# A change to a kernel

A Trainium2 kernel in raw Bass. Each change is traced through the code before it is run; then its result is given, and at the end why.

## The inputs

From the reference program:

~~~python
kernel_name = 'mk_vit_tower_cls_d1_tok_img1024_r4_669928'
~~~

The reference program's inputs, by name, type and shape:

~~~text
x: float32 [32, 256, 256, 1]
cls_tok: float32 [1, 1, 256]
L0_tok_Wa: float32 [1024, 1]
L0_tok_ba: float32 [1]
L0_tok_Wd1: float32 [3072, 3]
L0_tok_bd1: float32 [3]
L0_tok_Wd2: float32 [12288, 3]
L0_tok_bd2: float32 [3]
L0_tok_Wd3: float32 [49152, 3]
L0_tok_bd3: float32 [3]
L0_attn_R: float32 [256, 256]
L0_ffn_gate_w: float32 [8, 256]
L0_ffn_ln_gamma: float32 [256]
L0_ffn_ln_beta: float32 [256]
L0_ffn_fc1s: float32 [8, 1024, 256]
L0_ffn_b1s: float32 [8, 1024]
L0_ffn_fc2s: float32 [8, 256, 1024]
L0_ffn_b2s: float32 [8, 256]
~~~

## The kernel

This version passes the check below. Parts that the changes do not touch are left out, as marked.

~~~python
from contextlib import ExitStack
import concourse.bass as bass
from concourse import mybir
ALU = mybir.AluOpType
ACT = mybir.ActivationFunctionType
AX_X = mybir.AxisListType.X
F32 = mybir.dt.float32
F32R = mybir.dt.float32r
BF16 = mybir.dt.bfloat16
F16 = mybir.dt.float16
I32 = mybir.dt.int32
P = 128
NB = 32
NH = 2
D = 256
NT = 257
NE = 8
# ... lines 18 to 21 left out
DG = D + NE
# ... lines 23 to 26 left out
EPS = 1e-5
# ... lines 28 to 39 left out
def build_program(nc, x, cls_tok, Wa, ba, Wd1, bd1, Wd2, bd2, Wd3, bd3, R, gate_w, gate_wT, gamma, beta,
                  fc1T, b1, fc2T, b2, b2T, const, out, debug=None):
    ctx = ExitStack()
    with ctx:
        def sb(name, shape, dt=F32):
            return ctx.enter_context(nc.sbuf_tensor(name, shape, dt))
        def sem(name):
            return ctx.enter_context(nc.semaphore(name))
        rows = nc.dram_tensor("rows", [NB * NT, DG], F32).ap()
        out_rows = out.rearrange("b t d -> (b t) d")
        bank = [ctx.enter_context(nc.psum_tensor(f"bank{i}", [P, 512], F32)) for i in range(8)]
        Zb, Hb, Tb, Rb, Sb, Pb, Ab0, Ab1 = bank
# ... lines 52 to 56 left out
        C = sb("C", [P, NCONST])
        def cst(name):
            return C[:, CONST[name][0]:CONST[name][1]]
        ident = cst("ident")
# ... lines 61 to 67 stand in the diff
        b2c = sb("b2c", [P, NE, 2])
        bandb = sb("bandb", [NB, NJ])
        mhalf = sb("mhalf", [P, 6])
        GL = sb("GL", [P, NB, NH, NE])
        GM = sb("GM", [P, NB, NH, NE])
# ... lines 73 to 75 left out
        V = sb("V", [P, 2, NT])
        ge = sb("ge", [P, 2, NT])
        eq = sb("eq", [P, 2, NT])
        sc = sb("sc", [P, 2, NT])
        one = sb("one", [P, NT])
# ... lines 81 to 115 left out
        def sb(name, shape, dt=F32):
            return phase.enter_context(nc.sbuf_tensor(name, shape, dt))
# ... lines 118 to 121 left out
        def cut(n):
            a[0] += n
            assert a[0] <= 10816, a[0]
            return ARENA[:, a[0] - n:a[0]]
        WP = cut(NH * D * NJ).rearrange("p (h c j) -> p h c j", h=NH, c=D)
        bsum = [{lv: cut((D >> lv) * 3) for lv in (1, 2, 3)} for _ in range(NH)]
        band = {lv: cut(3 * (D >> lv) * 3).rearrange("p (k m) -> p k m", k=3) for lv in (1, 2, 3)}
        bandA = cut(32)
        Xc = [cut(NH * D).rearrange("p (h c) -> p h c", h=NH) for _ in range(2)]
        L1 = cut(NH * 128).rearrange("p (h c) -> p h c", h=NH)
        L2 = cut(NH * 64).rearrange("p (h c) -> p h c", h=NH)
        late, a[0] = a[0], 0
        Zw = cut(NH * D).rearrange("p (h c) -> p h c", h=NH)
        I2 = cut(NH * 64).rearrange("p (h c) -> p h c", h=NH)
# ... lines 136 to 142 stand in the diff
        a[0] = late
        Pr = [cut(388) for _ in range(2)]
        hc = [sb(f"hc{i}", [P, NH, D]) for i in range(4)]
# ... lines 146 to 151 stand in the diff
        ST = [sb(f"ST{i}", [P, 16]) for i in range(2)]
        A6 = sb("A6", [P, 6])
        N6 = [sb(f"N6{i}", [P, 6]) for i in range(2)]
        O1 = [sb(f"O1{i}", [P, 2]) for i in range(2)]
        nmx = [sb(f"nmx{i}", [P, 2]) for i in range(2)]
        rsm = [sb(f"rsm{i}", [P, 2]) for i in range(2)]
        W8 = sb("W8", [P, NB, 8])
        TUG = sb("TUG", [P, NB, NH, NE])
        TEG = sb("TEG", [P, NB, NH, NE])
        TST = sb("TST", [P, NB + 4, 16])
# ... lines 162 to 168 left out
        CX = sb("CX", [P, DG])
        ch = sb("ch", [P, DG])
# ... lines 171 to 174 left out
        cgl = sb("cgl", [P, NE])
# ... lines 176 to 182 left out
        yT = [[ctx.enter_context(nc.sbuf_tensor(f"y{'hl'[i]}{p}", [P, 2, 384], F32R)) for i in range(2)]
              for p in range(2)]
        yr = ctx.enter_context(nc.sbuf_tensor("yr", [P, 2, 384], F32))
        oT = ctx.enter_context(nc.sbuf_tensor("oT", [P, 2, TAIL_W], F32))
# ... lines 187 to 194 stand in the diff
        s = {n: sem(n) for n in names}
        def after(eng, name, count):
            if not isinstance(count, int) or count > 0:
                eng.wait_ge(s[name], count)
        def apart(eng):
# ... lines 200 to 205 stand in the diff
                self.h = i * (UNROLL // 2) + k // 2
        HEAD, TAIL = 4, 28
        def steps(eng, emit):
            def images(i, k, bounded):
                return [Step(i, k)] + [Step(i, k + d) if not bounded or 0 <= k + d < NB else None
                                       for d in range(1, -LAG - 1, -1)]
            for k in range(HEAD):
                emit(*images(0, k, True))
            with eng.Fori(HEAD // UNROLL, TAIL // UNROLL) as i:
                for k in range(UNROLL):
                    emit(*images(i, k, False))
            for k in range(TAIL, NB + LAG):
                emit(*images(0, k, True))
# ... lines 219 to 229 left out
        CUT = {3: (11, 22, 32, 42, 52, 62, 72, 72), 2: (10, 20, 30, 40, 48, 48, 48, 48)}
# ... lines 231 to 233 left out
        def second(prev, f):
            cut = CUT[3 if prev.c < 2 else 2]
# ... lines 236 to 264 left out
        def _(sp):
            sp.dma_start(C[:, :], const).then_inc(s["ld_const"], 16)
            for lv, W in ((1, Wd3), (3, Wd1), (2, Wd2)):
                rows_ = D >> lv
                sp.dma_start(band[lv][0:rows_, :, :], W.rearrange("(k y x) j -> y k (x j)", k=3, y=rows_))\
                    .then_inc(s[f"ld_band{lv}"], 16)
            sp.dma_start(bandA[0:32, :], Wa.rearrange("(y x) j -> y (x j)", y=32)).then_inc(s["ld_band0"], 16)
            n = NB * NH * D // 4
            for q in range(4):
                sp.dma_start(BIG[:, q * n:(q + 1) * n], x[:, q * n:(q + 1) * n]).then_inc(s[f"ld_x{q}"], 16)
                if q == 0:
                    sp.dma_start(clsb[:, :], cls_tok.rearrange("a b d -> (a b) d").partition_broadcast(P)
                                 .rearrange("p a d -> p (a d)")).then_inc(s["ld_cls"], 16)
# ... lines 278 to 284 stand in the diff
            sp.dma_start(b2c[:, :, :], b2T).then_inc(s["ld_par"], 16)
            after(sp, "cls_g", 1)
            cls_out = out.rearrange("b t d -> b (t d)")[:, 0:D]
            cls_rows = rows.rearrange("(b t) d -> b (t d)", b=NB)
            sp.dma_start(cls_out, cbs[0:NB, :]).then_inc(s["cls_st"], 16)
            sp.dma_start(cls_rows[:, 0:D], cyp[0:NB, :]).then_inc(s["cls_st"], 16)
            sp.dma_start(cls_rows[:, D:DG], vcls[0:NB, :]).then_inc(s["cls_st"], 16)
            out_img = out.rearrange("b t d -> b (t d)")
            rows_img = rows.rearrange("(b t) d -> b (t d)", b=NB)
            def emit(_t, _nxt, _a, _b, _c, _d, m):
                if m:
                    dst = out_img[bass.ds(m.n, 1), D:].rearrange("b (h p d) -> p (b h) d", h=NH, p=P)
                    sp.wait_ge(s["base"], m.n + 1)
                    sp.dma_start(dst, Bs[m.p][:, :, :]).then_inc(s[f"base_st{m.p}"], 16)
                    dst = rows_img[bass.ds(m.n, 1), DG:].rearrange("b (h p d) -> p (b h) d", h=NH, p=P)[:, :, 0:D]
                    sp.wait_ge(s["yp"], m.n + 1)
                    sp.dma_start(dst, Yp[m.p][:, :, :]).then_inc(s[f"yp_st{m.p}"], 16)
# ... lines 302 to 314 left out
            sp.wait_ge(s["cls_g"], 1)
            weights(0, 0, 0)
            vt = rows_img[:, DG:].rearrange("b (h p e) -> p b h e", h=NH, p=P)[:, :, :, D:DG]
            sp.wait_ge(s["gt_v"], 2)
            for h in range(NH):
                sp.dma_start(vt[:, :, h, :], GL[:, :, h, :]).then_inc(s["vt_st"], 16)
# ... lines 321 to 327 left out
            for r in range(3):
                sp.wait_ge(s[f"scat{r}"], 16 * 3 * NE)
        @block.gpsimd
        def _(po):
            g = nc.gpsimd
            g.memset(mhalf[:, :], -0.5).then_inc(s["zero"], 1)
            g.iota(iot[:, :], [[1, KTOK]], base=0, channel_multiplier=0, allow_small_or_imprecise_dtypes=True)\
                .then_inc(s["zero"], 1)
            po.wait_ge(s["cls_d"], 1)
            po.wait_ge(s["zero"], 1)
            g.tensor_tensor(cst8[:, 3:4], cst8[:, 2:3], mhalf[:, 0:1], ALU.pow).then_inc(s["cls_p"], 1)
            po.wait_ge(s["cls_d"], 2)
            g.tensor_tensor(cpw[:, 2:4], cpw[:, 0:2], mhalf[:, 0:2], ALU.pow).then_inc(s["cls_p"], 1)
            def columns(m):
                after(po, "xc", m.n)
                after(po, "z_done", m.n - 1)
                xv = XS[:, :, :, bass.ds(m.n, 1), :].rearrange("p h g b c -> p h g (b c)")
                x0, x1 = xv[:, :, :, 0::2], xv[:, :, :, 1::2]
                dst = Xc[m.p]
                g.tensor_tensor(L1.rearrange("p h (g c) -> p h g c", c=CG // 2), x0, x1, ALU.add).then_inc(s["xc_l"], 1)
                g.tensor_tensor(dst[:, :, 128:256].rearrange("p h (g c) -> p h g c", c=CG // 2), x0, x1, ALU.subtract)
                po.wait_ge(s["xc_l"], m.n * 2 + 1)
                g.tensor_tensor(L2[:, :, :], L1[:, :, 0::2], L1[:, :, 1::2], ALU.add).then_inc(s["xc_l"], 1)
                g.tensor_tensor(dst[:, :, 64:128], L1[:, :, 0::2], L1[:, :, 1::2], ALU.subtract)
# ... lines 352 to 367 stand in the diff
            steps(po, emit)
            def low(eh, q, layer):
                hi, lo = (w1s, w2s)[layer][eh]
                po.wait_ge(s["whi"], q * 2 + layer + 1)
                g.tensor_tensor(lo[:, :, :].rearrange("p a b -> p (a b)"), raw[:, :],
                                hi[:, :, :].rearrange("p a b -> p (a b)"), ALU.subtract).then_inc(s["wlo"], 1)
            low(0, 0, 0)
            low(0, 0, 1)
            tok = bass.IndirectOffsetOnAxis
            def gather(job):
                eh = job.eh
                for t, m in enumerate(SLOTS):
                    po.wait_ge(s["ixd"], job.q * 9 + t + 1)
                    apart(po)
# ... lines 382 to 384 left out
                if not isinstance(job.q, int) or job.q > 1:
                    for r in range(3):
                        po.wait_ge(s[f"scat{r}"], (job.q - 1) * 48)
# ... lines 388 to 390 left out
            def scatter(job):
                for t in range(job.t0, job.t1):
                    m = SLOTS[t]
                    po.wait_ge(s["omul"], job.q * 9 + t + 1)
                    if t == 0:
                        po.wait_ge(s["idc"], job.q + 1)
# ... lines 397 to 402 left out
            po.wait_ge(s["cls_st"], 48)
            for q in range(2):
                po.wait_ge(s[f"base_st{q}"], 16 * NB // 2)
                po.wait_ge(s[f"yp_st{q}"], 16 * NB // 2)
            po.wait_ge(s["vt_st"], 32)
            gather(Job(0, 0))
            def emit(prev, cur, nxt, _tiles):
                if nxt and cur.q_next and cur.c != 1:
                    low(1 - cur.eh, cur.q + 1, cur.c // 2)
                if prev:
                    scatter(prev)
                if cur and cur.c == 0 and cur.q_next:
                    gather(Job(cur.el, cur.eh * 3 + 3))
            jobs(po, emit)
        @block.scalar
        def _(act):
# ... lines 419 to 423 left out
            A = nc.scalar
            for h in range(NH):
                for n, levels in enumerate(((1, 3), (2,))):
                    act.wait_ge(s["rep"], 2 * h + n + 1)
                    for lv in levels:
                        last = A.activation(bsum[h][lv], RB[h][lv][1], ACT.Copy)
                    last.then_inc(s["wp_v"], 1)
            act.wait_ge(s["cls_d"], 3)
            A.activation(cgl[:, :], cgl[:, :], ACT.Tanh).then_inc(s["cls_a"], 1)
            act.wait_ge(s["z_c"], 3)
            A.activation(z2[:, 1:NJ], z2[:, 1:NJ], ACT.Exp)
            A.activation(z2[:, 0:1], zz[:, 0:1], ACT.Exp, scale=-1.0).then_inc(s["z_e"], 1)
            def emit(t, _nxt, _a, b, c, d, m):
                if d:
                    after(act, "pt", d.n - 1)
# ... lines 439 to 447 stand in the diff
                    act.wait_ge(s["et"], c.n + 1)
                    A.activation(ET[c.p][:, :, 1:NT], Tb[:, :].rearrange("p (c t) -> p c t", c=2), ACT.Copy)\
                        .then_inc(s["et_ev"], 1)
                if d:
                    after(act, "av", d.n - 1)
                    act.wait_ge(s["pt"], d.n + 1)
                    A.activation(PTS[d.p][:, :], Pb[:, 0:384], ACT.Copy).then_inc(s["pt_ev"], 1)
                if b:
                    after(act, "h1", b.n - 3)
                    act.wait_ge(s["st0_b"], b.n + 1)
# ... lines 458 to 464 stand in the diff
                    act.wait_ge(s["nrm"], t.n + 1)
                    for h in range(NH):
                        last = A.activation(Ex[b.r][:, h, 0:D], Hb[:, h * D:(h + 1) * D], ACT.Identity,
                                            bias=N6[t.p][:, h:h + 1], scale=ST[t.p][:, 8 + h:9 + h])
                    last.then_inc(s["hcE"], 1)
                if m:
                    after(act, f"yp_st{m.p}", m.h * 16)
                    act.wait_ge(s["nrm"], t.n + 1)
                    for h in range(NH):
                        last = A.activation(Yp[m.p][:, h, :], H1[m.p][:, h, :], ACT.Identity,
                                            bias=N6[t.p][:, 4 + h:5 + h], scale=ST[t.p][:, 12 + h:13 + h])
                    last.then_inc(s["yp"], 1)
                    after(act, f"base_st{m.p}", m.h * 16)
                    for h in range(NH):
                        last = A.activation(Bs[m.p][:, h, :], H1[m.p][:, h, :], ACT.Identity,
                                            bias=N6[t.p][:, 2 + h:3 + h], scale=O1[t.p][:, h:h + 1])
                    last.then_inc(s["base"], 1)
            steps(act, emit)
            def high(eh, q, layer):
                hi = (w1s, w2s)[layer][eh][0]
                act.wait_ge(s["wld"], (q * 2 + layer + 1) * 16)
                A.activation(hi[:, :, :].rearrange("p a b -> p (a b)"), raw[:, :], ACT.Copy).then_inc(s["whi"], 1)
            def high_rows(job):
                act.wait_ge(s["yr"], job.j + 1)
                after(act, "hmm", (job.j - 1) * 8)
                A.activation(yT[job.p][0][:, :, 0:job.w], yr[:, :, 0:job.w], ACT.Copy).then_inc(s["yhi"], 1)
            act.wait_ge(s["gt_c"], 6)
            A.activation(GM[:, :, :, :], GL[:, :, :, :], ACT.Tanh).then_inc(s["gt_t"], 1)
            def hidden(cur, f):
# ... lines 494 to 497 left out
                A.activation(h[:, 0:cur.w], h[:, 0:cur.w], ACT.Gelu_apprx_tanh,
                             bias=b1s[:, bass.ds(cur.e, 1), f]).then_inc(s["hact"], 1)
                act.wait_ge(s["hact"], n)
                A.activation(hT[cur.p][0][:, f, 0:cur.w], h[:, 0:cur.w], ACT.Copy).then_inc(s["hhi"], 1)
            def weighed(prev, t):
# ... lines 503 to 511 left out
                A.activation(ob[t % 3][0:m, :], src, ACT.Copy,
                             scale=yg[prev.eh][0:m, t, bass.ds(prev.e + D, 1)]).then_inc(s["omul"], 1)
            def emit(prev, cur, nxt, _tiles):
                for f in SLICES:
                    if cur:
                        hidden(cur, f)
                    if cur and cur.q_next and cur.c != 1 and f == SPLIT_AT:
                        high(1 - cur.eh, cur.q + 1, cur.c // 2)
                    if nxt and f == HIGH_AT:
                        high_rows(nxt)
                    if prev and prev.c < 2 and f in OB_AT:
                        weighed(prev, prev.t0 + OB_AT.index(f))
                    if prev and prev.c == 2 and f == OB_AT[-1]:
                        for t in range(prev.t0, prev.t1):
                            weighed(prev, t)
# ... lines 527 to 533 stand in the diff
        def _(pe):
            T = nc.tensor
            pe.wait_ge(s["ld_const"], 16)
            def repeat(lv, h, out_, k):
# ... lines 538 to 542 left out
                return T.matmul(out_, w, (bandA[src, :] if k is None else band[lv][src, k, :]), start=True, stop=True)
# ... lines 544 to 569 left out
            pe.wait_ge(s["cls_t"], 1)
            for c in range(2):
                last = T.transpose(Tb[:, c * P:(c + 1) * P], CX[:, c * P:(c + 1) * P], ident)
            last.then_inc(s["et0"], 1)
            pe.wait_ge(s["lg_r"], 1)
            T.matmul(Hb[0:NB, 0:NJ], lgr[:, :], cst("pick")[0:CG * NJ, :], start=True, stop=True).then_inc(s["z_mm"], 1)
            pe.wait_ge(s["bw_t"], 1)
            T.transpose(Hb[0:NJ, 32:32 + NB], bw[:, :], ident[0:NB, 0:NB]).then_inc(s["z_mm"], 1)
            pe.wait_ge(s["bw_c"], 1)
            for q in range(LEAF):
                last = T.matmul(Hb[:, 128 + q * NB:128 + (q + 1) * NB], cst("spread")[0:NJ, q * P:(q + 1) * P],
# ... lines 581 to 587 stand in the diff
                    pe.wait_ge(s["q"], b.n + 1)
                    T.matmul(Hb[:, :], cst("inv"), Q[b.p].rearrange("p h c -> p (h c)"), start=True, stop=True)\
                        .then_inc(s["h0"], 1)
                if c:
                    after(pe, "et_ev", c.n)
                    pe.wait_ge(s["hcE"], c.n + 1)
                    for j in range(2):
                        for h in range(NH):
                            last = T.transpose(Tb[:, j * D + h * P:j * D + (h + 1) * P],
                                               Ex[c.r][:, h, j * P:(j + 1) * P], ident)
                    last.then_inc(s["et"], 1)
                if a:
                    after(pe, "zw", a.n * 2)
                    pe.wait_ge(s["xc"], a.n + 1)
                    T.matmul(Zb[:, :], cst("fwd"), Xc[a.p].rearrange("p h c -> p (h c)"), start=True, stop=True)\
                        .then_inc(s["z_done"], 1)
                if d:
                    after(pe, "pt_ev", d.n)
                    pe.wait_ge(s["eg_ev"], d.n + 1)
                    pe.wait_ge(s["pexp"], d.n + 1)
                    for q, c0 in enumerate((1, 130, 258)):
                        last = T.transpose(Pb[:, q * P:(q + 1) * P], Pr[d.p][:, c0:c0 + P], ident)
                    last.then_inc(s["pt"], 1)
                if c:
                    after(pe, "er_ev", c.n)
                    pe.wait_ge(s["et_ev"], c.n + 1)
                    for e in range(2):
                        for j in range(2):
                            last = T.matmul(Rb[:, e * D:(e + 1) * D], Rw[:, j, e * P:(e + 1) * P],
                                            ET[c.p][:, j, 1:NT], start=(j == 0), stop=(j == 1))
                    last.then_inc(s["er"], 1)
                if d:
                    after(pe, "u", d.n)
                    pe.wait_ge(s["pt_ev"], d.n + 1)
                    T.matmul(Ab[0][:, 0:DG], PTS[d.p][:, 0:P], Ex[d.r][:, 0, :], start=True, stop=True)
                    T.matmul(Ab[1][:, 0:DG], PTS[d.p][:, P:2 * P], Ex[d.r][:, 0, :], start=True, stop=False)
# ... lines 624 to 640 stand in the diff
            steps(pe, emit)
            pe.wait_ge(s["vsp_t"], 1)
            for h in range(NH):
                for eh in range(2):
                    q = 2 * h + eh
                    last = T.transpose(bank[0][:, q * P:(q + 1) * P],
                                       GV[:, h, eh, :, :].rearrange("p e b -> p (e b)"), ident)
            last.then_inc(s["vsp"], 1)
            with pe.Fori(0, BITS // TESTS) as i:
                for u in range(TESTS):
                    pe.wait_ge(s["cn"], i * TESTS + u + 1)
                    T.matmul(bank[1][:, 0:2], sameh[:, :], cnt[:, :], start=True, stop=True).then_inc(s["thr"], 1)
            pe.wait_ge(s["tk_c"], 1)
            T.matmul(bank[2][:, 0:2], cst("same"), cgt[:, :], start=True, stop=True)
            T.matmul(bank[3][:, 0:2], cst("before"), tot[:, :], start=True, stop=True).then_inc(s["tk_mm"], 1)
            pe.wait_ge(s["tk_c"], 2)
            T.matmul(bank[4][:, 0:2], cst("before"), tot[:, :], start=True, stop=True).then_inc(s["tk_mm"], 1)
# ... lines 658 to 711 left out
            def emit(prev, cur, nxt, tiles):
                if cur:
                    if cur.c == 0:
                        pe.wait_ge(s["wlo"], cur.q * 2 + 1)
                    pe.wait_ge(s["yt"], cur.j + 1)
                for f in SLICES:
                    if cur:
                        first(cur, f)
                    if prev:
                        if prev.c == 0 and f == 0:
                            pe.wait_ge(s["wlo"], prev.q * 2 + 2)
                        for u, n in second(prev, f):
                            (token_term if prev.c < 2 else tail_term)(prev, u, n)
                        if prev.c == 2 and f == BACK_AT:
                            tail_back(prev)
                    if nxt and f == TURN_AT:
                        turn(nxt)
                    for tile in spread(tiles, f, 8):
                        place(*tile)
# ... lines 731 to 737 left out
        def _(dve):
# ... lines 739 to 770 left out
            def link(ins):
                k[0] += 1
                ins.then_inc(s["cls_t2"], 1)
                dve.wait_ge(s["cls_t2"], k[0])
# ... lines 775 to 777 left out
            v.tensor_scalar(cst8[:, 2:3], cst8[:, 1:2], EPS, None, ALU.add).then_inc(s["cls_d"], 1)
            v.tensor_reduce(sg[:, :], gwb[:, :, :], AX_X, ALU.add)
            dve.wait_ge(s["cls_p"], 1)
# ... lines 781 to 786 left out
            v.tensor_copy(junk[:, 0:1], CX[:, 0:1]).then_inc(s["cls_t"], 1)
# ... lines 788 to 793 left out
            v.tensor_scalar(cpw[:, 1:2], cst8[:, 5:6], 1.0 + EPS, EPS * EPS, ALU.mult, ALU.add).then_inc(s["cls_d"], 1)
            dve.wait_ge(s["cls_p"], 2)
# ... lines 796 to 800 left out
            v.tensor_scalar(cyp[:, :], ch[:, 0:D], cst8[:, 4:5], cpw[:, 3:4], ALU.subtract, ALU.mult)\
                .then_inc(s["cls_d"], 1)
            dve.wait_ge(s["cls_a"], 1)
            v.tensor_scalar(vcls[:, :], cgl[:, :], 1.0, 0.5, ALU.add, ALU.mult).then_inc(s["cls_g"], 1)
            dve.wait_ge(s["cls_g"], 1)
# ... lines 806 to 813 left out
            v.tensor_tensor(LM[:, :, :], Zb[0:CG * NJ, 0:NB * CG].rearrange("p (b c) -> p b c", c=CG),
                            cst("diag")[0:CG * NJ, :].unsqueeze(1).to_broadcast([CG * NJ, NB, CG]), ALU.mult)\
                .then_inc(s["lg_m"], 1)
# ... lines 817 to 825 stand in the diff
            dve.wait_ge(s["ld_bias"], 64)
            v.tensor_tensor(zz[:, :], Hb[0:NB, 0:NJ], bandb[:, :], ALU.add).then_inc(s["z_c"], 1)
            dve.wait_ge(s["z_c"], 1)
            v.tensor_reduce(mx3[:, :], zz[:, 1:NJ].rearrange("p (l j) -> p l j", j=3), AX_X, ALU.max)\
                .then_inc(s["z_c"], 1)
# ... lines 831 to 834 left out
            v.tensor_reduce(mx3[:, :], z2[:, 1:NJ].rearrange("p (l j) -> p l j", j=3), AX_X, ALU.add)
            link(v.tensor_scalar(bw[:, 0:1], z2[:, 0:1], 1.0, None, ALU.add))
            v.reciprocal(mx3[:, :], mx3[:, :])
            link(v.reciprocal(bw[:, 0:1], bw[:, 0:1]))
            v.tensor_tensor(bw[:, 1:NJ].rearrange("p (l j) -> p l j", j=3), z2[:, 1:NJ].rearrange("p (l j) -> p l j", j=3),
                            mx3[:, :].unsqueeze(2).to_broadcast([NB, 3, 3]), ALU.mult).then_inc(s["bw_t"], 1)
            dve.wait_ge(s["z_mm"], 2)
            v.tensor_copy(bwT[:, :], Hb[0:NJ, 32:32 + NB]).then_inc(s["bw_c"], 1)
            dve.wait_ge(s["w8_mm"], 1)
            for q, (c0, c1) in enumerate(((0, 1), (1, 2), (2, 4), (4, 8))):
                last = v.tensor_copy(W8[:, :, c0:c1],
# ... lines 846 to 851 stand in the diff
                if b:
                    dve.wait_ge(s["h0"], b.n + 1)
# ... lines 854 to 863 stand in the diff
                    for h in range(NH):
                        last = v.bn_aggr(st[:, 2 * h:2 + 2 * h], bn0[:, h, :])
                    last.then_inc(s["st0"], 1)
                if d:
# ... lines 868 to 881 stand in the diff
                        w = W8[:, bass.ds(a.n, 1), g0:g1].to_broadcast([P, NH, g1 - g0]).unsqueeze(3)\
                            .to_broadcast([P, NH, g1 - g0, 32])
                        v.tensor_tensor(Zw.rearrange("p h (g c) -> p h g c", g=8)[:, :, g0:g1, :],
                                        Zb[:, :].rearrange("p (h g c) -> p h g c", h=NH, g=8)[:, :, g0:g1, :], w,
                                        ALU.mult).then_inc(s["zw"], 1)
                    dve.wait_ge(s["zw"], a.n * 2 + 1)
                    lo, hi = Zw[:, :, 0:32], Zw[:, :, 32:64]
                    v.tensor_tensor(I2[:, :, 0::2], lo, hi, ALU.add)
                    v.tensor_tensor(I2[:, :, 1::2], lo, hi, ALU.subtract).then_inc(s["inv"], 1)
                    dve.wait_ge(s["zw"], a.n * 2 + 2)
                    dve.wait_ge(s["inv"], a.n * 2 + 1)
# ... lines 893 to 906 stand in the diff
                    hi = Zw[:, :, 128:256]
                    v.tensor_tensor(Q[a.p][:, :, 0::2], I1[:, :, :], hi, ALU.add)
                    v.tensor_tensor(Q[a.p][:, :, 1::2], I1[:, :, :], hi, ALU.subtract).then_inc(s["q"], 1)
                if d:
                    st_next = ST[1 - t.p]
                    dve.wait_ge(s["av"], d.n + 1)
                    for h in range(NH):
                        last = v.scalar_tensor_tensor(out=U[d.p][:, h, :], in0=CX[:, :],
                                                      scalar=Pr[d.p][:, 129 * h:129 * h + 1],
                                                      in1=Ab[h][:, 0:DG], op0=ALU.mult, op1=ALU.add)
# ... lines 917 to 919 left out
                    dve.wait_ge(s["rv"], d.n + 1)
                    for h in range(NH):
                        last = v.scalar_tensor_tensor(out=H1[d.p][:, h, :], in0=U[d.p][:, h, 0:D],
                                                      scalar=st_next[:, 14 + h:15 + h], in1=hc[d.r][:, h, :],
# ... lines 924 to 943 stand in the diff
                        last = v.bn_aggr(ST[1 - t.p][:, 4 + 2 * h:6 + 2 * h], bn1[:, h, :])
                    last.then_inc(s["st1"], 1)
            steps(dve, emit)
            dve.wait_ge(s["tab"], NB + LAG)
            dve.wait_ge(s["tug"], NB)
            dve.wait_ge(s["teg"], NB)
            sh = [P, NB, NH, NE]
            def col(a, b, step=1, late=LAG):
                return TST[:, late:late + NB, a:b:step]
            def wide(ap):
                return ap.unsqueeze(3).to_broadcast(sh)
            v.tensor_scalar(sd0[:, :, :], col(1, 4, 2, 1), EPS, None, ALU.add)
            v.tensor_tensor(dm[:, :, :], col(0, 4, 2, 1), col(4, 8, 2), ALU.subtract)
            v.tensor_tensor(GL[:, :, :, :], TUG[:, :, :, :], wide(col(14, 16)), ALU.mult).then_inc(s["gt_c"], 1)
            dve.wait_ge(s["gt_c"], 1)
            v.tensor_tensor(sd0[:, :, :], sd0[:, :, :], col(8, 10, 1, 1), ALU.mult).then_inc(s["gt_c"], 1)
# ... lines 960 to 963 left out
            v.tensor_tensor(TEG[:, :, :, :], TEG[:, :, :, :], wide(sd0[:, :, :]), ALU.mult).then_inc(s["gt_c"], 1)
            dve.wait_ge(s["gt_c"], 3)
            v.tensor_tensor(GL[:, :, :, :], GL[:, :, :, :], TEG[:, :, :, :], ALU.add).then_inc(s["gt_c"], 1)
# ... lines 967 to 969 left out
            v.tensor_tensor(GL[:, :, :, :], GL[:, :, :, :], wide(col(10, 12)), ALU.mult).then_inc(s["gt_c"], 1)
# ... lines 971 to 975 left out
            for h in range(NH):
                v.tensor_scalar(GL[:, :, h, :], GM[:, :, h, :], 1.0, 0.5, ALU.add, ALU.mult).then_inc(s["gt_v"], 1)
# ... lines 978 to 982 left out
            def test(n):
# ... lines 984 to 991 left out
                v.scalar_tensor_tensor(out=mm2[:, :], in0=bank[1][:, 0:2], scalar=KTOK - 0.5, in1=bit[:, :],
                                       op0=ALU.is_ge, op1=ALU.mult).then_inc(s["step"], 1)
                v.scalar_tensor_tensor(out=Tp[:, :], in0=bank[1][:, 0:2], scalar=KTOK - 0.5, in1=Tc[:, :],
                                       op0=ALU.is_ge, op1=ALU.mult).then_inc(s["step"], 1)
                dve.wait_ge(s["step"], n * 6 + 3)
                v.tensor_tensor(Tc[:, :], Tn[:, :], mm2[:, :], ALU.add).then_inc(s["step"], 1)
                v.tensor_scalar(bit[:, :], bit[:, :], 0.5, None, ALU.mult).then_inc(s["step"], 1)
# ... lines 999 to 1025 left out
            v.tensor_copy(tot[:, :], sc[:, :, NT - 1]).then_inc(s["tk_c"], 1)
# ... lines 1027 to 1041 left out
            def one_hot(job):
# ... lines 1043 to 1046 left out
                v.scalar_tensor_tensor(out=oh[:, :], in0=iot[:, :], scalar=finM[:, bass.ds(job.el, 1), job.eh],
                                       in1=ohu[:, :], op0=ALU.is_lt, op1=ALU.mult).then_inc(s["ohd"], 1)
            def place(job, t):
# ... lines 1050 to 1058 left out
                v.tensor_copy(SM[0:m, t, :], B[0:m, NT:NT + 3]).then_inc(s["row"], 1)
# ... lines 1060 to 1106 left out
            def emit(prev, cur, nxt, tiles):
                for f in SLICES:
                    if cur:
                        low_hidden(cur, f)
                    if prev and f in OT_AT:
                        u = OT_AT.index(f)
                        if prev.c < 2:
                            with_bias(prev, prev.t0 + u)
                        elif u < 2:
                            tail_bias(prev, u)
                    if nxt and f == TURN_AT:
                        scaled(nxt)
                    if nxt and f == LOW_AT:
# ... lines 1120 to 1126 stand in the diff
                place(Job(0, 0), t)
                if t == 5:
                    scaled(Job(0, 0))
                if t == 6:
                    low_rows(Job(0, 0))
            jobs(dve, emit)
def constants():
    import numpy as np
    c = np.zeros((P, NCONST), np.float32)
    def put(name, a):
        c[:a.shape[0], CONST[name][0]:CONST[name][1]] = a
    put("ident", np.eye(P))
    haar, scale = np.zeros((P, P)), np.zeros(P)
    level = np.zeros(P, int)
# ... lines 1141 to 1183 left out
    put("rep3", np.concatenate([q[:32, None] == 16 * h + (q[None, :] >> 3) for h in range(NH)], 1))
    return c
def kernel(x, cls_tok, L0_tok_Wa, L0_tok_ba, L0_tok_Wd1, L0_tok_bd1, L0_tok_Wd2, L0_tok_bd2, L0_tok_Wd3, L0_tok_bd3,
           L0_attn_R, L0_ffn_gate_w, L0_ffn_ln_gamma, L0_ffn_ln_beta, L0_ffn_fc1s, L0_ffn_b1s, L0_ffn_fc2s, L0_ffn_b2s):
    import numpy as np
    import concourse.bacc as bacc
    from concourse.bass_utils import run_bass_kernel_spmd
    def lay(a, *shape):
        return np.ascontiguousarray(a).reshape(shape)
    arrays = {
        "x": lay(np.asarray(x).reshape(NB, NH, P, D // CG, CG).transpose(2, 1, 3, 0, 4), P, NB * NH * D),
        "cls_tok": np.asarray(cls_tok),
        "Wa": np.asarray(L0_tok_Wa), "ba": np.asarray(L0_tok_ba),
# ... lines 1197 to 1203 stand in the diff
        "beta": lay(np.asarray(L0_ffn_ln_beta).reshape(2, P).T, P, 2),
        "fc1T": lay(np.asarray(L0_ffn_fc1s).transpose(0, 2, 1).reshape(NE, 2, P, NF).transpose(0, 2, 1, 3), NE, P, 2 * NF),
        "b1": lay(np.asarray(L0_ffn_b1s).reshape(NE, 8, P).transpose(2, 0, 1), P, NE, 8),
        "fc2T": lay(np.asarray(L0_ffn_fc2s).transpose(0, 2, 1).reshape(NE, 8, P, D).transpose(0, 2, 1, 3), NE, P, 8 * D),
        "b2": np.asarray(L0_ffn_b2s),
        "b2T": lay(np.asarray(L0_ffn_b2s).reshape(NE, 2, P).transpose(2, 0, 1), P, NE, 2),
        "const": constants(),
    }
    arrays = {k: np.ascontiguousarray(a) for k, a in arrays.items()}
# ... lines 1213 to 1215 left out
    out = nc.dram_tensor("out_0", (NB, NT, D), F32, kind="ExternalOutput").ap()
# ... lines 1217 to 1219 left out
~~~

## The check

Each version is built for the chip and then run in the instruction-level simulator with its race detector on. The run must end, and the outputs must be finite and agree with the reference within bounds. A version can fail by a data race, a semaphore race, a deadlock, NaN or inf, wrong values, a read of memory that it has not written, or a refusal by the build. The simulator fills memory that was never written with NaN and refuses most reads of bytes that still belong to an earlier tile. The race detector takes semaphore waits and drains, with what follows from them, as order. Queue order serves between TensorE's matmuls and transposes, except in the row-tile case below; on another engine it does not order a compute instruction's write after an earlier compute instruction's read, whatever the distance. It also counts as data races, when nothing orders them, two engines on one PSUM bank and 32-partition quadrant, reads included; two matmuls from different row tiles of one tiling mode into one bank and quadrant; and two Pool instructions in which different Q7 cores both read or both write the same 16 partitions, the cores being counted from each operand's start partition. A wait on an engine's compute instruction covers its earlier compute instructions. Most reads of SBUF or PSUM bytes last written under another tensor's name are refused, padding included.

## Change 1, to the kernel above

~~~diff
--- before.py
+++ after.py
@@ -61,7 +61,6 @@
         identb = sb("identb", [P, P], BF16)
         causalb = sb("causalb", [P, P], BF16)
         Rw = sb("Rw", [P, 2, D])
-        gwT = sb("gwT", [P, 2, NE])
         gam = sb("gam", [P, 2])
         bet = sb("bet", [P, 2])
         b1s = sb("b1s", [P, NE, 8])
@@ -136,7 +135,6 @@
         I1 = cut(NH * 128).rearrange("p (h c) -> p h c", h=NH)
         Q = [cut(NH * D).rearrange("p (h c) -> p h c", h=NH) for _ in range(2)]
         Ex = [cut(NH * DG).rearrange("p (h c) -> p h c", h=NH) for _ in range(4)]
-        ERT = [cut(2 * D).rearrange("p (c t) -> p c t", c=2) for _ in range(2)]
         PTS = [cut(384) for _ in range(2)]
         U = [cut(NH * DG).rearrange("p (h c) -> p h c", h=NH) for _ in range(2)]
         assert a[0] <= late - 2 * NH * D - NH * 192
@@ -146,6 +144,7 @@
         gwb = sb("gwb", [P, NE, D])
         clsb = sb("clsb", [P, D])
         ET = [sb(f"ET{i}", [P, 2, NT]) for i in range(2)]
+        GT = [sb(f"GT{i}", [P, 2, NE + NT]) for i in range(2)]
         H1 = [sb(f"H1{i}", [P, NH, D]) for i in range(2)]
         Bs = [sb(f"Bs{i}", [P, NH, D]) for i in range(2)]
         Yp = [sb(f"Yp{i}", [P, NH, D]) for i in range(2)]
@@ -187,8 +186,8 @@
         ob = [ctx.enter_context(nc.sbuf_tensor(f"ob{i}", [P, D], F32)) for i in range(3)]
         yg = [ctx.enter_context(nc.sbuf_tensor(f"yg{i}", [P, 9, DG], F32)) for i in range(2)]
         names = """ld_const ld_x0 ld_x1 ld_x2 ld_x3 ld_par ld_band0 ld_band1 ld_band2 ld_band3 ld_bias ld_cls cvt wp wp_part wp_v rep lg_mm lg_m lg_r z_mm z_c z_e bw_t bw_c w8_mm w8
-            cls_d cls_p cls_a cls_t et0 cls_st cls_g zero
-            xc xc_l z_done zw inv q h0 st0_b st0 var pow nrm hcE et et_ev er er_ev eg eg_ev sm nmax pexp pt pt_ev av u h1 rv
+            cls_d cls_p cls_a cls_t et0 et_cls g_cls cls_st cls_g zero
+            xc xc_l z_done zw inv q h0 st0_b st0 var pow nrm hcE et et_ev er er_ev eg_ev sm nmax pexp pt pt_ev av u h1 rv
             st1_b st1 tug teg base yp tab base_st0 base_st1 yp_st0 yp_st1
             gt_c gt_t gt_v vt_st vsp_t vsp thr tc cn tk_c tk_mm
             ohd smm smc ixc ixd wld bld0 bld1 whi wlo hhi hlo yhi yr gat00 gat01 gat02 gat10 gat11 gat12 yt_t yt hmm hact om oadd omul omt oev obk scat0 scat1 scat2 idc""".split()
@@ -200,6 +199,8 @@
             eng.nop(nofuse=True)
         LAG = 4
         UNROLL = 4
+        W0, W1 = NE + 129, NE + NT
+        KEYS = ((NE, W0), (W0 + NE, W0 + W1))
         class Step:
             def __init__(self, i, k):
                 self.n, self.p, self.r = i * UNROLL + k, k % 2, k % 4
@@ -278,7 +279,8 @@
                     sp.dma_start(gwb[:, :, :], gate_w.unsqueeze(0).partition_broadcast(P)
                                  .rearrange("p a e d -> p (a e) d")).then_inc(s["ld_cls"], 16)
             sp.dma_start(Rw[:, :, :], R.rearrange("(c p) e -> p c e", p=P)).then_inc(s["ld_par"], 16)
-            sp.dma_start(gwT[:, :, :], gate_wT).then_inc(s["ld_par"], 16)
+            for q in range(2):
+                sp.dma_start(GT[q][:, :, 0:NE], gate_wT).then_inc(s["ld_par"], 16)
             sp.dma_start(gam[:, :], gamma).then_inc(s["ld_par"], 16)
             sp.dma_start(bet[:, :], beta).then_inc(s["ld_par"], 16)
             sp.dma_start(b1s[:, :, :], b1).then_inc(s["ld_par"], 16)
@@ -352,16 +354,39 @@
                 po.wait_ge(s["xc_l"], m.n * 2 + 2)
                 g.tensor_tensor(dst[:, :, 0:32], L2[:, :, 0::2], L2[:, :, 1::2], ALU.add)
                 g.tensor_tensor(dst[:, :, 32:64], L2[:, :, 0::2], L2[:, :, 1::2], ALU.subtract).then_inc(s["xc"], 1)
-            def emit(t, nxt, _a, b, _c, _d, m):
+            def emit(t, nxt, _a, b, _c, d, m):
+                st = ST[t.p]
+                if d:
+                    po.wait_ge(s["eg_ev"], d.n + 1)
+                    apart(po)
+                    g.tensor_copy(TEG[:, bass.ds(d.n, 1), :, :].rearrange("p b h e -> p (b h) e"), Ex[d.r][:, :, D:DG])\
+                        .then_inc(s["teg"], 1)
+                if m:
+                    po.wait_ge(s["u"], m.n + 1)
+                    apart(po)
+                    g.tensor_copy(TUG[:, bass.ds(m.n, 1), :, :].rearrange("p b h e -> p (b h) e"), U[m.p][:, :, D:DG])\
+                        .then_inc(s["tug"], 1)
                 if b:
                     after(po, "hcE", b.n - 1)
+                    po.wait_ge(s["st0"], b.n + 1)
+                if m:
+                    po.wait_ge(s["st1"], m.n + 1)
+                apart(po)
+                g.tensor_scalar(A6[:, 0:4], st[:, 1:8:2], EPS, None, ALU.add)
+                g.tensor_scalar(A6[:, 4:6], st[:, 5:8:2], 1.0 + EPS, EPS * EPS, ALU.mult, ALU.add)\
+                    .then_inc(s["var"], 1)
                 po.wait_ge(s["var"], t.n + 1)
-                g.tensor_tensor(ST[t.p][:, 8:14], A6[:, :], mhalf[:, :], ALU.pow).then_inc(s["pow"], 1)
+                g.tensor_tensor(st[:, 8:14], A6[:, :], mhalf[:, :], ALU.pow).then_inc(s["pow"], 1)
+                po.wait_ge(s["pow"], t.n + 1)
+                apart(po)
+                g.scalar_tensor_tensor(out=N6[t.p][:, 0:4], in0=st[:, 8:12], scalar=-1.0, in1=st[:, 0:8:2],
+                                       op0=ALU.mult, op1=ALU.mult)
+                g.scalar_tensor_tensor(out=N6[t.p][:, 4:6], in0=st[:, 12:14], scalar=-1.0, in1=st[:, 4:8:2],
+                                       op0=ALU.mult, op1=ALU.mult)
+                g.tensor_scalar(O1[t.p][:, :], st[:, 10:12], 1.0, None, ALU.add).then_inc(s["nrm"], 1)
                 if nxt:
                     columns(nxt)
-                po.wait_ge(s["pow"], t.n + 1)
-                g.tensor_copy(TST[:, bass.ds(t.n, 1), :].rearrange("p b k -> p (b k)"), ST[t.p][:, :])\
-                    .then_inc(s["tab"], 1)
+                g.tensor_copy(TST[:, bass.ds(t.n, 1), :].rearrange("p b k -> p (b k)"), st[:, :]).then_inc(s["tab"], 1)
             for q in range(4):
                 po.wait_ge(s[f"ld_x{q}"], 16)
             columns(Step(0, 0))
@@ -439,9 +464,9 @@
                     after(act, "u", d.n - 1)
                     after(act, "rv", d.n - 1)
                     act.wait_ge(s["nmax"], d.n + 1)
-                    A.activation(Pr[d.p][:, 0:129], Sb[:, 0:129], ACT.Exp, bias=nmx[d.p][:, 0:1],
+                    A.activation(Pr[d.p][:, 0:129], Sb[:, KEYS[0][0]:KEYS[0][1]], ACT.Exp, bias=nmx[d.p][:, 0:1],
                                  accum_out=rsm[d.p][:, 0:1])
-                    A.activation(Pr[d.p][:, 129:386], Sb[:, 129:386], ACT.Exp, bias=nmx[d.p][:, 1:2],
+                    A.activation(Pr[d.p][:, 129:386], Sb[:, KEYS[1][0]:KEYS[1][1]], ACT.Exp, bias=nmx[d.p][:, 1:2],
                                  accum_out=rsm[d.p][:, 1:2]).then_inc(s["pexp"], 1)
                 if c:
                     after(act, "sm", c.n - 1)
@@ -458,7 +483,7 @@
                     A.activation(hc[b.r][:, :, :], Hb[:, :].rearrange("p (h c) -> p h c", h=NH), ACT.Copy)
                 if c:
                     act.wait_ge(s["er"], c.n + 1)
-                    A.activation(ERT[c.p][:, :, :], Rb[:, :].rearrange("p (c t) -> p c t", c=2), ACT.Copy)\
+                    A.activation(GT[c.p][:, :, NE + 1:], Rb[:, :].rearrange("p (c t) -> p c t", c=2), ACT.Copy)\
                         .then_inc(s["er_ev"], 1)
                 if b:
                     after(act, "av", b.n - 3)
@@ -527,7 +552,7 @@
             act.wait_ge(s["xc"], NB)
             high(0, 0, 0)
             high(0, 0, 1)
-            act.wait_ge(s["ld_par"], 96)
+            act.wait_ge(s["ld_par"], 112)
             high_rows(Job(0, 0))
             jobs(act, emit)
         @block.tensor
@@ -581,7 +606,13 @@
                                 bwT[:, :], start=True, stop=True)
             last.then_inc(s["w8_mm"], 1)
             pe.wait_ge(s["cvt"], 1)
-            pe.wait_ge(s["ld_par"], 96)
+            pe.wait_ge(s["ld_par"], 112)
+            pe.wait_ge(s["et_cls"], 1)
+            for e in range(2):
+                for j in range(2):
+                    last = T.matmul(Rb[:, e:e + 1], Rw[:, j, e * P:(e + 1) * P], ET[0][:, j, 0:1],
+                                    start=(j == 0), stop=(j == 1))
+            last.then_inc(s["g_cls"], 1)
             def emit(_t, _nxt, a, b, c, d, _m):
                 if b:
                     after(pe, "hcE", b.n)
@@ -624,17 +655,11 @@
                     T.matmul(Ab[1][:, 0:DG], PTS[d.p][:, 2 * P:3 * P], Ex[d.r][:, 1, :], start=False, stop=True)\
                         .then_inc(s["av"], 1)
                 if c:
-                    for h in range(NH):
-                        for j in range(2):
-                            last = T.matmul(Pb[:, 400 + h * NE:400 + (h + 1) * NE],
-                                            ET[c.p][:, j, 1 + h * P:1 + (h + 1) * P], gwT[:, j, :],
-                                            start=(j == 0), stop=(j == 1))
-                    last.then_inc(s["eg"], 1)
                     after(pe, "pexp", c.n)
                     pe.wait_ge(s["er_ev"], c.n + 1)
-                    for h, (c0, w) in enumerate(((0, 129), (129, 257))):
+                    for h, (c0, w) in enumerate(((0, W0), (W0, W1))):
                         for j in range(2):
-                            T.matmul(Sb[:, c0:c0 + w], ERT[c.p][:, j, h * P:(h + 1) * P], ET[c.p][:, j, 0:w],
+                            T.matmul(Sb[:, c0:c0 + w], ET[c.p][:, j, 1 + h * P:1 + (h + 1) * P], GT[c.p][:, j, 0:w],
                                      start=(j == 0), stop=False)
                         last = T.matmul(Sb[:, c0 + w - P:c0 + w], identb[:, :], causalb[:, :], start=False, stop=True)
                     last.then_inc(s["sm"], 1)
@@ -817,9 +842,8 @@
             dve.wait_ge(s["lg_m"], 1)
             v.tensor_reduce(lgr[:, :], LM[:, :, :], AX_X, ALU.add).then_inc(s["lg_r"], 1)
             dve.wait_ge(s["et0"], 1)
-            for q in range(2):
-                last = v.tensor_copy(ET[q][:, :, 0], Tb[:, 0:D].rearrange("p (c t) -> p c t", c=2)[:, :, 0])
-            link(last)
+            v.tensor_copy(ET[0][:, :, 0], Tb[:, 0:D].rearrange("p (c t) -> p c t", c=2)[:, :, 0])\
+                .then_inc(s["et_cls"], 1)
             for q in range(2):
                 link(v.memset(ST[q][:, :], 1.0))
             dve.wait_ge(s["z_mm"], 1)
@@ -846,6 +870,10 @@
                                      Hb[:, 128 + q * NB:128 + (q + 1) * NB].unsqueeze(2).to_broadcast([P, NB, c1 - c0]))
             last.then_inc(s["w8"], 1)
             dve.wait_ge(s["w8"], 1)
+            dve.wait_ge(s["g_cls"], 1)
+            for q in range(2):
+                last = v.tensor_copy(GT[q][:, :, NE], Rb[:, 0:2])
+            link(last)
             def emit(t, _nxt, a, b, c, d, m):
                 st = ST[t.p]
                 after(dve, "tab", t.n - 1)
@@ -854,10 +882,6 @@
                     for h in range(NH):
                         last = v.bn_stats(bn0[:, h, :], Hb[:, h * D:(h + 1) * D])
                     last.then_inc(s["st0_b"], 1)
-                if d:
-                    dve.wait_ge(s["eg_ev"], d.n + 1)
-                    v.tensor_copy(TEG[:, bass.ds(d.n, 1), :, :].rearrange("p b h e -> p (b h) e"), Ex[d.r][:, :, D:DG])\
-                        .then_inc(s["teg"], 1)
                 if b:
                     dve.wait_ge(s["st0_b"], b.n + 1)
                     apart(dve)
@@ -868,14 +892,6 @@
                     dve.wait_ge(s["pexp"], d.n + 1)
                     after(dve, "tab", t.n)
                     v.reciprocal(ST[1 - t.p][:, 14:16], rsm[d.p][:, :]).then_inc(s["rv"], 1)
-                if b:
-                    dve.wait_ge(s["st0"], b.n + 1)
-                if m:
-                    dve.wait_ge(s["st1"], m.n + 1)
-                after(dve, "pow", t.n)
-                v.tensor_scalar(A6[:, 0:4], st[:, 1:8:2], EPS, None, ALU.add)
-                v.tensor_scalar(A6[:, 4:6], st[:, 5:8:2], 1.0 + EPS, EPS * EPS, ALU.mult, ALU.add)\
-                    .then_inc(s["var"], 1)
                 if a:
                     dve.wait_ge(s["z_done"], a.n + 1)
                     for g0, g1 in ((0, 2), (2, 8)):
@@ -893,14 +909,6 @@
                     hi = Zw[:, :, 64:128]
                     v.tensor_tensor(I1[:, :, 0::2], I2[:, :, :], hi, ALU.add)
                     v.tensor_tensor(I1[:, :, 1::2], I2[:, :, :], hi, ALU.subtract).then_inc(s["inv"], 1)
-                if b:
-                    after(dve, "hcE", b.n - 1)
-                dve.wait_ge(s["pow"], t.n + 1)
-                v.scalar_tensor_tensor(out=N6[t.p][:, 0:4], in0=st[:, 8:12], scalar=-1.0, in1=st[:, 0:8:2],
-                                       op0=ALU.mult, op1=ALU.mult)
-                v.scalar_tensor_tensor(out=N6[t.p][:, 4:6], in0=st[:, 12:14], scalar=-1.0, in1=st[:, 4:8:2],
-                                       op0=ALU.mult, op1=ALU.mult)
-                v.tensor_scalar(O1[t.p][:, :], st[:, 10:12], 1.0, None, ALU.add).then_inc(s["nrm"], 1)
                 if a:
                     dve.wait_ge(s["inv"], a.n * 2 + 2)
                     after(dve, "h0", a.n - 1)
@@ -924,20 +932,18 @@
                                                       op0=ALU.mult, op1=ALU.add)
                     last.then_inc(s["h1"], 1)
                 if c:
-                    dve.wait_ge(s["eg"], c.n + 1)
-                    v.tensor_copy(Ex[c.r][:, :, D:DG], Pb[:, 400:416].rearrange("p (h e) -> p h e", h=NH))\
+                    dve.wait_ge(s["sm"], c.n + 1)
+                    for h, (k0, k1) in enumerate(KEYS):
+                        last = v.tensor_reduce(nmx[c.p][:, h:h + 1], Sb[:, k0:k1], AX_X, ALU.max, negate=True)
+                    last.then_inc(s["nmax"], 1)
+                    v.tensor_copy(Ex[c.r][:, :, D:DG],
+                                  Sb[:, 0:NH * W0].rearrange("p (h e) -> p h e", h=NH)[:, :, 0:NE])\
                         .then_inc(s["eg_ev"], 1)
-                    dve.wait_ge(s["sm"], c.n + 1)
-                    v.tensor_reduce(nmx[c.p][:, 0:1], Sb[:, 0:129], AX_X, ALU.max, negate=True)
-                    v.tensor_reduce(nmx[c.p][:, 1:2], Sb[:, 129:386], AX_X, ALU.max, negate=True)\
-                        .then_inc(s["nmax"], 1)
                 if d:
                     dve.wait_ge(s["h1"], d.n + 1)
                     for h in range(NH):
                         last = v.bn_stats(bn1[:, h, :], H1[d.p][:, h, :])
                     last.then_inc(s["st1_b"], 1)
-                    v.tensor_copy(TUG[:, bass.ds(d.n, 1), :, :].rearrange("p b h e -> p (b h) e"), U[d.p][:, :, D:DG])\
-                        .then_inc(s["tug"], 1)
                     dve.wait_ge(s["st1_b"], d.n + 1)
                     apart(dve)
                     for h in range(NH):
@@ -1120,7 +1126,7 @@
                         low_rows(nxt)
                     for tile in spread(tiles, f, 8):
                         place(*tile)
-            dve.wait_ge(s["ld_par"], 96)
+            dve.wait_ge(s["ld_par"], 112)
             dve.wait_ge(s["zero"], 2)
             one_hot(Job(0, 0))
             for t in range(9):
@@ -1197,7 +1203,7 @@
         "Wd1": np.asarray(L0_tok_Wd1), "bd1": np.asarray(L0_tok_bd1),
         "Wd2": np.asarray(L0_tok_Wd2), "bd2": np.asarray(L0_tok_bd2),
         "Wd3": np.asarray(L0_tok_Wd3), "bd3": np.asarray(L0_tok_bd3),
-        "R": np.asarray(L0_attn_R),
+        "R": lay(np.asarray(L0_attn_R).T, D, D),
         "gate_w": np.asarray(L0_ffn_gate_w),
         "gate_wT": lay(np.asarray(L0_ffn_gate_w).T.reshape(2, P, NE).transpose(1, 0, 2), P, 2, NE),
         "gamma": lay(np.asarray(L0_ffn_ln_gamma).reshape(2, P).T, P, 2),
~~~

### Trace

1. Hunks in order.
   - `gwT` and the arena views `ERT` go; `GT` ([P,2,265] x2, phase memory) comes.
   - Semaphores: `eg` goes, `et_cls` and `g_cls` come. `W0`=137, `W1`=265, KEYS (8,137) and (145,402).
   - SP loads gate_wT into both `GT`, so `ld_par` goes to 112.
   - Pool takes over the TEG and TUG copies, A6, N6 and O1.
   - ACT exponentiates the KEYS slices of `Sb` and evacuates `Rb` into `GT`.
   - PE adds a class product into `Rb`; scores use `ET` stationary and `GT` moving, and the gate matmuls into `Pb` go.
   - DVE loses the moved work, copies the class column into `GT`, reads the gate logits from `Sb`. R is transposed on the host.

2. Algebra. Before: ERT = R^T E^T, then ERT^T E^T = E R E^T. Now `Rw` holds R^T, so `Rb` = R E^T, and ET^T times GT gives E R E^T. Columns 0:8 hold gate logits, column 8 the class key, and then the patches. Half 0 spans 0..137 with its mask at 9..137. Half 1 spans 137..402 with its mask at 274..402. Key widths are 129 and 257, matching `Pr[0:129]` and `Pr[129:386]`. 402 fp32 columns fit one bank. The second `start=True` clears bits, but half 0 is already finished, so its data stays. Values agree.

3. `ld_par`: Rw, GT, GT, gam, bet, b1s, b2c is 7 DMAs, 112. All three visible waits use 112.

4. Is `GT` fully written before its reads? Columns 0:8 come from DMA, column 8 from DVE, 9:265 from ACT. PE waits `er_ev`. The DVE copy precedes `st0`, which leads through Pool `nrm`, `hcE`, `et` and `et_ev` to `er`, so the class column and the `Rb` read are both ordered before `er(0)`. ET[1] column 0 is no longer written; matmuls read only `1:NT`, and the class product reads ET[0] only. Reuse of `GT[c.p]` two images later sits behind `after(act, "sm", c.n - 1)`.

5. Arena. The second layout now ends at 512+128+256+1024+2112+768+1056 = 5856 words. The first layout up to `late` is 5120+1344+2016+32+1024+256+128 = 9920 with NJ = 10, so the assertion bound is 8512 and it holds. The phase grows by 4240 bytes, `ctx` loses 64; the total and the later aliases depend on lines left out.

6. Pool reuse. U: Pool reads image n in step n+4; DVE rewrites that slot in step n+5, after `after(dve, "tab", t.n)`, which needs Pool step n+4 complete. Ex gate columns: read in step n+3, rewritten in step n+6 after tab reaches n+5. A6: the self-wait on `pow` covers its previous read. Whether ACT's `Yp` reads of N6 are ordered before Pool's rewrite may rest on lines left out at 917 to 919.

7. Does Pool step 0 wait for ST? There b, d and m are all None, so before
   `g.tensor_scalar(A6[:, 0:4], st[:, 1:8:2], EPS, ...)`
   Pool has waited only on `cls_d` up to 2, its own semaphores and the four `ld_x`. ST[0] is set by DVE's `link(v.memset(ST[q][:, :], 1.0))`, which comes after the `lg_m` and `et0` waits, later than `cls_d` 2. `columns(Step(0, 0))` adds no DVE wait. In the old code both were on DVE and `link` waited. So the Pool read of ST[0] and the write of `st[:, 8:14]` are unordered with the memset: a data race. If Pool arrives first it also reads unwritten bytes. Step 1 waits `st0`, so it is ordered. TST row 0 is not among the rows `col` uses in the printed lines, with offsets 1 and LAG, so the values may survive.

8. Do DVE and ACT meet on bank `Sb`? DVE for image n now does: wait `sm`, two reduces with `last.then_inc(s["nmax"], 1)`, then
   `v.tensor_copy(Ex[c.r][:, :, D:DG], Sb[:, 0:NH * W0]...)` with `eg_ev`.
   ACT for that image does `act.wait_ge(s["nmax"], d.n + 1)` and then
   `A.activation(Pr[d.p][:, 0:129], Sb[:, KEYS[0][0]:KEYS[0][1]], ACT.Exp, ...)`.
   The `nmax` increment precedes the gate copy, so that wait does not cover it. Does another ACT wait? In the `d` block `pt` is waited to d-1, `u` and `rv` to d-1: all older images. For image 0 these vanish and only `nmax` >= 1 remains. `eg_ev` is waited by PE and Pool, not by ACT in this block. Thus two reads of one bank and quadrant from two engines are unordered. The Trainium skill's page on PSUM states that ScalarE-read with VectorE-read on one bank and quadrant collides even at disjoint columns. Formerly the gate copy read `Pb`, and `nmax` followed both reduces, so no DVE read of `Sb` came after it.

9. PE rewriting `Sb` for image n+1: its `pexp` wait covers ACT, and `pe.wait_ge(s["eg_ev"], d.n + 1)` earlier in that step covers the DVE copy. No deadlock: DVE step t needs Pool up to step t-1, while Pool step t needs `st0` of DVE step t, given before any wait on that Pool step.

10. Two faults of one kind stand. Step 0 of Pool races the ST memset, and every image has the gate copy and the exponential unordered on `Sb`. Both hold on every schedule as missing order; a read of unwritten bytes of ST is possible if Pool runs ahead, but depends on timing. The forecast is a data race.

Verdict before the run: it fails with a data race (chance of passing: 4 in 100).

### Result

The version was refused by the build.

~~~text
ValueError: I-286: Engine Pool is invalid for TensorScalarPtr instruction. Must be DVE. A scalar_tensor_tensor runs only on the Vector engine (DVE), and the compiler refuses the program. Use nc.vector.scalar_tensor_tensor
  line 332, in build_program: @block.gpsimd
  line 393, in _: steps(po, emit)
  line 214, in steps: emit(*images(0, k, True))
  line 382, in emit: g.scalar_tensor_tensor(out=N6[t.p][:, 0:4], in0=st[:, 8:12], scalar=-1.0, in1=st[:, 0:8:2],
~~~

## Trying a fix

The message refuses `scalar_tensor_tensor` on Pool: the instruction belongs to DVE alone. Its line 382 is the first of two such calls that change 1 moved from DVE into Pool's `emit`, for `N6[t.p][:, 0:4]`; the call for `N6[t.p][:, 4:6]` has the same fault. Pool's `tensor_scalar` calls for `A6` were traced before it without refusal. To keep the work on Pool, the repair must form minus mean times column 8 to 13 of `st` from permitted Pool operations. Negating into `N6` before `var`, then multiplying in place after `pow`, needs no new tensor or semaphore. The build stopped before the faults of steps 7 and 8 could show, so those are mended too: Pool must wait for the `ST` memset, and ACT for the gate copy out of `Sb`.

~~~diff
--- before.py
+++ after.py
@@ -373,4 +373,6 @@
                     po.wait_ge(s["st1"], m.n + 1)
                 apart(po)
+                g.tensor_scalar(N6[t.p][:, 0:4], st[:, 0:8:2], -1.0, None, ALU.mult)
+                g.tensor_scalar(N6[t.p][:, 4:6], st[:, 4:8:2], -1.0, None, ALU.mult)
                 g.tensor_scalar(A6[:, 0:4], st[:, 1:8:2], EPS, None, ALU.add)
                 g.tensor_scalar(A6[:, 4:6], st[:, 5:8:2], 1.0 + EPS, EPS * EPS, ALU.mult, ALU.add)\
@@ -380,8 +382,6 @@
                 po.wait_ge(s["pow"], t.n + 1)
                 apart(po)
-                g.scalar_tensor_tensor(out=N6[t.p][:, 0:4], in0=st[:, 8:12], scalar=-1.0, in1=st[:, 0:8:2],
-                                       op0=ALU.mult, op1=ALU.mult)
-                g.scalar_tensor_tensor(out=N6[t.p][:, 4:6], in0=st[:, 12:14], scalar=-1.0, in1=st[:, 4:8:2],
-                                       op0=ALU.mult, op1=ALU.mult)
+                g.tensor_tensor(N6[t.p][:, 0:4], st[:, 8:12], N6[t.p][:, 0:4], ALU.mult)
+                g.tensor_tensor(N6[t.p][:, 4:6], st[:, 12:14], N6[t.p][:, 4:6], ALU.mult)
                 g.tensor_scalar(O1[t.p][:, :], st[:, 10:12], 1.0, None, ALU.add).then_inc(s["nrm"], 1)
                 if nxt:
@@ -391,4 +391,5 @@
                 po.wait_ge(s[f"ld_x{q}"], 16)
             columns(Step(0, 0))
+            po.wait_ge(s["w8"], 1)
             steps(po, emit)
             def low(eh, q, layer):
@@ -464,5 +465,5 @@
                     after(act, "u", d.n - 1)
                     after(act, "rv", d.n - 1)
-                    act.wait_ge(s["nmax"], d.n + 1)
+                    act.wait_ge(s["eg_ev"], d.n + 1)
                     A.activation(Pr[d.p][:, 0:129], Sb[:, KEYS[0][0]:KEYS[0][1]], ACT.Exp, bias=nmx[d.p][:, 0:1],
                                  accum_out=rsm[d.p][:, 0:1])
~~~

Pool keeps only operations it already ran in the trace, and the `var` wait covers the negated means before they are multiplied. `w8` follows the `ST` memsets on DVE and needs no Pool step, so no cycle arises. `eg_ev` follows both reduces and the gate copy, so it replaces `nmax`. `N6` is written earlier but behind the same `hcE` or `st1` wait. The remaining risk is left-out ordering: `base` before `H1` is rewritten, and memory aliased by later tensors. Chance of passing: 70 in 100.

The patched version passed the check.

The run confirms that the four hunks together build and pass the check; it was not run on a chip. It shows neither the `ST` race nor the `Sb` race alone, so those hunks are not proven singly. The patch cures the refusal and keeps the normalisation on Pool. The exponential now waits for the gate copy, as it did before change 1, when DVE issued that copy ahead of the reduces. `w8` comes later than the memsets need. No printed wait on `nmax` remains.

## Why change 1 failed

The rule is the build's own, taken from the message: this instruction kind exists on the Vector engine alone. No operand value or timing matters, since the call is refused while `steps` emits the first image group. Before the change these two lines were `v.scalar_tensor_tensor` on DVE, where the form is legal. Negating the mean first gives the same product, up to sign placement.

The trace in hindsight. No step tested whether the moved instructions exist on Pool. Step 1 listed N6 among the moved work, and steps 6 and 7 went on to reuse and ordering, taking it for granted that the call builds. In the printed code the passing kernel uses that form only as `v.scalar_tensor_tensor`, while its printed Pool compute calls are `tensor_tensor`, `tensor_copy`, `iota` and `memset`. That should have raised the question, though only the engine rule settles it.

The two races in steps 7 and 8 follow from the printed lines but were not run, since the failing version was never built. The patched version has neither: `po.wait_ge(s["w8"], 1)` orders Pool after the `ST` memsets, and ACT's wait on `eg_ev` covers the gate copy out of `Sb` as well as the reduces before it. Step 10's forecast of a data race, repeated in the verdict, was false: a refusal by the build comes before any race can be met.

To carry over. When a block moves to another engine, check each instruction kind against what that engine accepts before tracing its order; a `scalar_tensor_tensor` must stay on the Vector engine or, for Pool, be split into forms such as `tensor_scalar` and `tensor_tensor`.
